# A change to a kernel

A Trainium2 kernel in raw Bass. Each change is traced through the code before it is run; then its result is given, and at the end why.

## The inputs

From the reference program:

~~~python
kernel_name = 'mk_hybrid_d1_jaxref_r8_ab92a6'
~~~

The reference program's inputs, by name, type and shape:

~~~text
L0_attn_a_x: float32 [8, 512, 128]
L0_attn_a_norm_w: float32 [128]
L0_attn_a_in_proj_W: float32 [128, 772]
L0_attn_a_conv_W: float32 [4, 512]
L0_attn_a_conv_b: float32 [512]
L0_attn_a_dt_bias: float32 [4]
L0_attn_a_A_log: float32 [4]
L0_attn_a_D: float32 [4]
L0_attn_a_gnorm_w: float32 [256]
L0_attn_a_zero_W: float32 [128, 256]
L0_attn_a_one_W: float32 [128, 256]
L0_attn_a_fusion_W: float32 [768, 128]
L0_attn_b_Wqkv_w: float32 [384, 128]
L0_attn_b_Wqkv_b: float32 [384]
L0_attn_b_out_w: float32 [128, 128]
L0_attn_b_out_b: float32 [128]
L0_attn_b_distance_decay: float32 [1]
L0_ffn_wqkv: float32 [2, 128, 1536]
L0_ffn_q_scale: float32 [2, 64]
L0_ffn_k_scale: float32 [2, 64]
L0_ffn_wo: float32 [2, 512, 128]
L0_ffn_ln_g: float32 [2, 128]
L0_ffn_ln_b: float32 [2, 128]
L0_ffn_w1: float32 [2, 128, 682]
L0_ffn_b1: float32 [2, 682]
L0_ffn_w2: float32 [2, 341, 128]
L0_ffn_b2: float32 [2, 128]
~~~

## The kernel

This version passes the check below. Parts that the changes do not touch are left out, as marked.

~~~python
import numpy as np
import concourse.bass as bass
from concourse import mybir
F32 = mybir.dt.float32
BF16 = mybir.dt.bfloat16
ALU = mybir.AluOpType
ACT = mybir.ActivationFunctionType
AX = mybir.AxisListType
P = 128
B, L = 8, 512
TPS = L // P
NT = B * TPS
# ... lines 13 to 32 left out
HA, DA = 16, 8
# ... lines 34 to 98 left out
def hybrid_block(nc, a, out):
    from contextlib import ExitStack
    ctx = ExitStack()
    with ctx:
# ... lines 103 to 107 left out
        bank = [ctx.enter_context(nc.psum_tensor(f"bank{i}", [P, 512], F32)) for i in range(8)]
        X = mem.take(NT, P)
        Y = mem.take(NT, P)
        tri = mem.take(4, P)
        ident, tri_le, tri_gt = tri[:, 0, :], tri[:, 1, :], tri[:, 2, :]
# ... lines 113 to 167 left out
        QC = mem.take(HA, L, dtype=BF16)
        KC = mem.take(HA, L, dtype=BF16)
        mem.at = max(mem.at, values_end)
        AV = mem.take(TPS, HA, 2 * DA)
        S = mem.take(4, TPS, L)
# ... lines 173 to 262 left out
        conv_begun, xy_added = sem("conv_begun"), sem("xy_added")
        blk_done, conv_step, z_done, dt_taken, z_copied = sem("blk_done"), sem("conv_step"), sem("z_done"), sem("dt_taken"), sem("z_copied")
# ... lines 265 to 270 left out
        gn_ready, gT_done, gT_ready, fuse_done, fuse_added = sem("gn_ready"), sem("gT_done"), sem("gT_ready"), sem("fuse_done"), sem("fuse_added")
# ... lines 272 to 294 left out
        def start_pool(pool):
# ... lines 296 to 302 left out
            nc.gpsimd.tensor_copy(ident_b[:, :], ident)
# ... lines 304 to 323 left out
        def prepare_pe(pe):
            pe.wait_ge(prep_w, 16 * PREP_LOADS)
            for i in range(4):
                last = nc.tensor.transpose(bank[0][:, i * P:(i + 1) * P], prep_in[:, i, :], ident)
# ... lines 328 to 391 left out
        def first_x(pe, q):
            for j in range(TPS):
                pe.wait_ge(y_in[j], (48 if j else 32) * (q + 1))
                nc.tensor.transpose(bank[1][:, j * P:(j + 1) * P], yq[:, j, :], ident).then_inc(xT_done, 1)
# ... lines 396 to 506 left out
        def transformer_pe(pe, call):
            def x_transpose(q, j, first):
# ... lines 509 to 511 left out
                nc.tensor.transpose(bank[1 if first else 2][:, j * P:(j + 1) * P], yq[:, j, :], ident).then_inc(xT_done, 1)
# ... lines 513 to 524 left out
            def qk_transpose_one(q, j, i):
                pe.wait_ge(roped_done, 8 * q + 2 * j + i + 5)
                for b in range(PAIRS):
                    last = nc.tensor.transpose(bank[5 + i][:, b * P:(b + 1) * P], roped[:, i, b * P:(b + 1) * P], ident)
# ... lines 529 to 532 left out
            def scores(q, j, written, ff_ahead=False):
# ... lines 534 to 539 left out
                for e in range(2):
# ... lines 541 to 544 left out
                    for half in range(2):
                        first = 1 if j == 0 and half == 0 else 0
                        nc.tensor.matmul(bank[3 + e][half * WIN:(half + 1) * WIN, :], ident_b[rows, rows],
                                         band_b[rows, first, :, :].rearrange("p b w -> p (b w)"),
                                         start=True, stop=False, skip_group_check=True)
                for b in range(PAIRS):
                    for e in range(2):
                        rows = slice(e * DH, (e + 1) * DH)
                        for half in range(2):
                            last = nc.tensor.matmul(bank[3 + e][half * WIN:(half + 1) * WIN, b * P:(b + 1) * P],
                                                    qT[rows, b, half * WIN:(half + 1) * WIN],
                                                    kT[rows, b, j * P + half * WIN:(j + 1) * P + half * WIN],
                                                    start=False, stop=(b == PAIRS - 1), skip_group_check=True)
                        if b == PAIRS - 1:
                            last.then_inc(sim_done, 1)
            def prob_transpose(q, j, e, more):
# ... lines 561 to 564 left out
                for b in range(PAIRS):
                    last = nc.tensor.transpose(bank[5 + e][:, b * P:(b + 1) * P], prob[:, e, b, :], ident)
                last.then_inc(pT_done, 1)
            def weigh_values(q, j):
# ... lines 569 to 572 left out
                for b in range(PAIRS):
                    for half, v in ((0, VA), (1, V)):
                        for e in range(2):
                            h = 2 * b + e
                            last = nc.tensor.matmul(bank[7][e * DH:(e + 1) * DH, b * P + half * WIN:b * P + (half + 1) * WIN],
                                                    v[:, j, h * DH:(h + 1) * DH], probT[:, e, b, half * WIN:(half + 1) * WIN],
                                                    start=True, stop=True, skip_group_check=True)
# ... lines 580 to 615 left out
            def ff_normed(q, first=False):
# ... lines 617 to 619 left out
                for j in range(TPS):
                    last = nc.tensor.transpose(bank[2][:, j * P:(j + 1) * P], fn[:, j, :], ident)
                last.then_inc(fnT_done, 1)
            def ff_up(q, i, odd, first=False):
# ... lines 624 to 631 left out
                for half in (1, 0):
                    to = bank[3 + 2 * ((odd + i) % 2) + half][0:n, :]
                    nc.tensor.matmul(to, w1[:, half * HID + at:half * HID + at + n], fnT[:, odd, :],
                                     start=True, stop=True).then_inc(up_done, 1)
            def ff_down(q, odd, to):
                pe.wait_ge(down_added, q)
                pe.wait_ge(hidden_ready, 3 * q + 5)
                for j in range(TPS):
                    for i in range(3):
                        last = nc.tensor.matmul(to[:, j * P:(j + 1) * P], hidden[:, odd, i, j * P:(j + 1) * P],
# ... lines 642 to 859 left out
        def transformer_dve(dve, call):
# ... lines 861 to 952 left out
            def ff_add(s, q, frm, last_layer):
# ... lines 954 to 956 left out
                to = X if last_layer else Y
                y = to[:, bass.ds(4 * s, TPS), :].rearrange("p o d -> p (o d)")
# ... lines 959 to 1087 left out
        def decayed_x(pe):
            pe.wait_ge(ln_ready, B * NORM_A + 1)
            for j in range(TPS):
                last = nc.tensor.transpose(bank[1][:, j * P:(j + 1) * P], Y[:, j, :], ident)
# ... lines 1092 to 1120 left out
        def decayed_combine(sp, t, half):
            heads = slice(half * HA // 2, (half + 1) * HA // 2)
            to = (QC, KC)[t]
            parts = parts_dram[t].rearrange("a (d h) n -> a d (h n)", d=DA)[:, :, half * HALF:(half + 1) * HALF]
            for x in range(PARTS):
                rows = to[x * PARTS * DA:(x + 1) * PARTS * DA, heads, :].rearrange("r h n -> r (h n)")
# ... lines 1127 to 1150 left out
        def decayed_pe(pe):
            def x_transpose(q):
                pe.wait_ge(a_staged, q)
                for j in range(TPS):
                    last = nc.tensor.transpose(bank[7][:, j * P:(j + 1) * P], aseq[:, j * P:(j + 1) * P], ident)
# ... lines 1156 to 1177 left out
            def turn(q, h, c):
# ... lines 1179 to 1181 left out
                for t in range(TPS):
                    last = nc.tensor.transpose(bank[SCORE_BANKS + (64 * q + 4 * h + c) % TURN_BANKS][:, t * P:(t + 1) * P], S[:, h % 4, t, c * P:(c + 1) * P], ident)
                last.then_inc(at_done, 1)
            def weigh(q, g, c):
# ... lines 1186 to 1190 left out
                for i in range(4):
                    last = nc.tensor.matmul(bank[6][32 * i:32 * i + 2 * DA, :], AV[:, c, 4 * g + i, :], AT[:, i, c, :],
                                            start=(c == 0), stop=(c == TPS - 1), skip_group_check=True)
                last.then_inc(av_out, 1)
            def untranspose(q, g):
                pe.wait_ge(aoT_ready, 4 * q + g + 1)
                for t in range(TPS):
                    last = nc.tensor.transpose(bank[6][:, t * P:(t + 1) * P], aoT[:, t * P:(t + 1) * P], ident)
                last.then_inc(ao_done, 1)
            def out_transpose(q, more, ahead):
# ... lines 1201 to 1205 left out
                for t in range(TPS):
                    last = nc.tensor.transpose(bank[7][:, t * P:(t + 1) * P], ao[:, t, :], ident)
# ... lines 1208 to 1314 left out
        def decayed_dve(dve):
# ... lines 1316 to 1328 left out
            def divide(q, g):
# ... lines 1330 to 1333 left out
                to = ao[:, :, 32 * g:32 * g + 32].rearrange("p t (i d) -> p t i d", d=DA)
                nc.vector.tensor_tensor(to, o[:, :, :, 0:DA], bc(ainv[:, :, :], 3, DA), ALU.mult).then_inc(ao_ready, 1)
# ... lines 1336 to 1396 left out
                        norm_rstd(pool, LN_START + LN_STEPS * NORM[1] + 1, 0, FIRST)
                    if more and h == 1:
                        stage(q + 1)
                    if more and h in (6, 8):
                        for step in range(3):
                            split_step(pool, q + 1, h // 2 - 3, step)
            for q in range(0, B - 2):
                sequence(q, True, True)
            sequence(B - 2, True, False, True)
            sequence(B - 1, False)
            pool.wait_ge(attn_w, (DEPTH + 1) * (16 * ATTN_LOADS))
            rope_table(0)
            rope_table(1)
            transformer_zeros(pool)
        def decayed_zeros_pool(pool):
            nc.gpsimd.memset(AV[:, :, :, :], 1.0)
        def mamba_load_sp(sp):
            def load(to, src):
                sp.dma_start(to, src).then_inc(mamba_w, 16)
            load(w_in, a["L0_attn_a_in_proj_W"])
            load(norm_w, a["L0_attn_a_norm_w"].rearrange("(i p) -> p i", p=P))
            for i in range(4):
                load(conv_w[:, i, :], a["L0_attn_a_conv_W"][:, i * P:(i + 1) * P].rearrange("k p -> p k"))
            load(conv_b, a["L0_attn_a_conv_b"].rearrange("(i p) -> p i", p=P))
        def norm_rms(pool, n, s, slot, count=TPS):
            pool.wait_ge(ln_rstd, n)
            hold(pool)
            r = rms_all[:, slot:slot + count]
            rstd = rstd_all[:, slot:slot + count]
            nc.gpsimd.tensor_tensor(r, rstd, rstd, ALU.mult).then_inc(rms_step, 1)
            pool.wait_ge(rms_step, 4 * n - 3)
            hold(pool)
            nc.gpsimd.tensor_tensor(r, r, mv_all[:, slot:slot + count, 1], ALU.mult).then_inc(rms_step, 1)
            pool.wait_ge(rms_step, 4 * n - 2)
            hold(pool)
            nc.gpsimd.tensor_scalar(r, r, EPS, None, ALU.add).then_inc(rms_step, 1)
            pool.wait_ge(rms_step, 4 * n - 1)
            hold(pool)
            nc.gpsimd.tensor_tensor(r2_all[:, bass.ds(4 * s, count)], r, minus_half[:, 0:count], ALU.pow).then_inc(rms_step, 1)
        def mamba_start_pool(pool):
            nc.gpsimd.memset(ones[:, :], 1.0)
            nc.gpsimd.memset(ones_l[:, :], 1.0)
            norm_rstd(pool, 1, 0, FIRST)
            norm_rms(pool, 1, 0, 0, FIRST)
        def mamba_start_pe(pe):
            pe.wait_ge(tri_in, 16)
            pe.wait_ge(fold_w, 16 * FOLD_LOADS)
            for i in range(4):
                last = nc.tensor.transpose(bank[0][:, i * P:(i + 1) * P], zero_one[:, i // 2, (i % 2) * P:(i % 2 + 1) * P], ident)
            last.then_inc(m_fold, 1)
        def mamba_load_act(act):
            def row(name):
                return a["L0_attn_a_" + name].rearrange("(o n) -> o n", o=1)
            act.dma_start(zero_one[:, 0, :], a["L0_attn_a_zero_W"]).then_inc(fold_w, 16)
            act.dma_start(zero_one[:, 1, :], a["L0_attn_a_one_W"]).then_inc(fold_w, 16)
            act.dma_start(fusion[:, :, :], a["L0_attn_a_fusion_W"].rearrange("(i p) n -> p i n", p=P)).then_inc(fold_w, 16)
            x = a["L0_attn_a_x"].rearrange("b (t p) d -> p (b t) d", p=P)
            act.dma_start(X[:, FIRST:NT, :], x[:, FIRST:NT, :]).then_inc(x_in[1], 16)
            act.dma_start(gnorm, a["L0_attn_a_gnorm_w"].rearrange("(i p) -> p i", p=P)).then_inc(mamba_v, 16)
            act.dma_start(dt_bias, row("dt_bias").to_broadcast([P, NH])).then_inc(mamba_v, 16)
            act.dma_start(a_neg, row("A_log").to_broadcast([P, NH])).then_inc(mamba_v, 16)
            act.dma_start(d_skip, row("D").to_broadcast([P, NH])).then_inc(mamba_v, 16)
        def mamba_start_act(act):
            nc.scalar.preload_act_table_set("natural_log_exp_and_others")
            act.wait_ge(m_fold, 1)
            nc.scalar.activation(zoT[:, :, :].rearrange("p i n -> p (i n)"), bank[0][:, :], ACT.Copy).then_inc(m_folded, 1)
        def mamba_start_dve(dve):
            dve.wait_ge(x_in[0], 16)
            norm_stats(dve, 1, 0, 0, FIRST)
            for s in range(2):
                norm_apply(dve, 1, s, 4 * s)
            dve.wait_ge(x_in[1], 16)
            norm_stats(dve, 2, 2, FIRST, NT - FIRST)
            dve.wait_ge(fold_w, 16 * FOLD_LOADS)
            dve.wait_ge(mamba_w, 16 * MAMBA_LOADS)
            dve.wait_ge(mamba_v, 16 * VECTOR_LOADS)
            nc.vector.tensor_scalar(a_neg, a_neg, A_LOG_MAX, None, ALU.min).then_inc(m_clip, 1)
            for i in range(2):
                last = nc.vector.tensor_scalar(fusion[:, i, :], fusion[:, i, :], gnorm[:, i:i + 1], None, ALU.mult)
            last.then_inc(m_clip, 1)
# ... lines 1477 to 1482 stand in the diff
                    last = nc.tensor.transpose(bank[1][:, j * P:(j + 1) * P], mseq[:, j, :], ident)
                last.then_inc(mxT_done, 1)
            def project(r, odd, b, to):
                if b == 0:
                    pe.wait_ge(xnT_ready, r + 1)
                nc.tensor.matmul(to[:, :], w_in[:, DI + b * P:DI + (b + 1) * P], xnT[:, odd, :],
                                 start=True, stop=True).then_inc(blk_done, 1)
            def project_z(r, odd, b, to):
                x = xnT[:, odd, b * P:(b + 1) * P]
                nc.tensor.matmul(to[:, 0:DI], x, w_in[:, 0:DI], start=True, stop=True)
                return nc.tensor.matmul(to[:, DI:NZ], x, w_in[:, 2 * DI + 2 * DS:2 * DI + 2 * DS + NH],
                                        start=True, stop=True)
            def project_linear(r, odd, b, to):
                tok = slice(b * P, (b + 1) * P)
                if b == 0:
                    pe.wait_ge(cum_ready, r + 1)
                nc.tensor.matmul(to[:, LIN:LIN + P], xnT[:, odd, tok], folded[:, 0, :], start=True, stop=False)
                return nc.tensor.matmul(to[:, LIN:LIN + P], cumT[:, odd, tok], folded[:, 1, :], start=False, stop=True)
            def produce(q, odd, j, more, more2, first=False, block=True, rows=True):
                r, b = (q + 1, j + 1) if j < 3 else (q + 2, 0)
                has_z, has_linear = (more if j < 3 else more2), more
                if has_z and block:
                    pe.wait_ge(conv_step, 3 if first else 12 * r + 3 * b)
                    project(r, 1 - odd if j < 3 else odd, b, bank[0])
                if has_linear and rows:
                    pe.wait_ge(z_copied, 4 * r + b)
                    if has_z:
                        last = project_z(r, 1 - odd if j < 3 else odd, b, bank[1])
                    last = project_linear(q + 1, 1 - odd, j, bank[1])
                    last.then_inc(z_done, 1)
            def tile_a(q, odd, j):
                n = 4 * q + j
                tok = slice(j * P, (j + 1) * P)
                if j < 2:
                    pe.wait_ge(xc_ready, 2 * q + j + 1)
                pe.wait_ge(xt_ready, n + 1)
                for i in range(3):
                    last = nc.tensor.transpose(bank[2][:, i * P:(i + 1) * P], xc[:, odd, i, tok], ident)
                last.then_inc(mt_done, 1)
                pe.wait_ge(mm_ready, n + 1)
                pe.wait_ge(arep_ready, n + 1)
                for i, w in enumerate((tri_le, tri_gt, ones[:, :])):
                    nc.tensor.matmul(bank[4][:, i * NH:(i + 1) * NH], w, da[:, odd, j, :], start=True, stop=True)
                nc.tensor.matmul(bank[4][:, P:2 * P], xc[:, odd, 2, tok], xc[:, odd, 3, tok],
                                 start=True, stop=True).then_inc(cumg_done, 1)
            def tile_seg(q, j):
                pe.wait_ge(lt_ready, 4 * q + j + 1)
                nc.tensor.matmul(bank[3][:, :], tri_gt, arep[:, j % 2, :, :].rearrange("p h t -> p (h t)"), start=True, stop=False)
                nc.tensor.matmul(bank[3][:, :], ident_b, causal_b[:, :, :].rearrange("p h t -> p (h t)"),
                                 start=False, stop=True).then_inc(seg_done, 1)
            def tile_b(q, odd, j):
                n = 4 * q + j
                tok = slice(j * P, (j + 1) * P)
                pe.wait_ge(mm_ready, n + 2)
                pe.wait_ge(xdt_ready, n + 1)
                pe.wait_ge(mixed, n + 1)
                for h in range(NH):
                    last = nc.tensor.matmul(bank[5][:, h * HD:(h + 1) * HD], MT[:, j % 2, h, :], xdt[:, j % 2, h * HD:(h + 1) * HD],
                                            start=True, stop=True)
                if j:
                    last = nc.tensor.matmul(bank[6][:, 0:DI], xc[:, odd, 3, tok], state[:, :], start=True, stop=True)
                if j < TPS - 1:
                    pe.wait_ge(xw_ready, n + 1)
                    last = nc.tensor.matmul(bank[6][:, DI:2 * DI], xt[:, j % 2, 2 * P:3 * P], xw[:, j % 2, :], start=True, stop=True)
                last.then_inc(y_done, 1)
            def tile_c(q, j):
                n = 4 * q + j
                pe.wait_ge(gn_ready, n + 1)
                pe.wait_ge(gT_ready, n + 1)
                pe.wait_ge(fuse_added, n + 1)
                for i in range(2):
                    last = nc.tensor.transpose(bank[7][:, i * P:(i + 1) * P], gnormed[:, j % 2, i * P:(i + 1) * P], ident)
                last.then_inc(gT_done, 1)
            def tile_d(q, j):
                pe.wait_ge(gT_ready, 4 * q + j + 2)
                for i in range(2):
                    last = nc.tensor.matmul(bank[7][:, DI:DI + P], gT[:, j % 2, i, :], fusion[:, i, :], start=(i == 0), stop=(i == 1))
                last.then_inc(fuse_done, 1)
            def sequence(q, odd, before, more, more2):
                for j in range(TPS):
                    one, two = back(q, odd, j, 1), back(q, odd, j, 2)
                    tile_a(q, odd, j)
                    if j == 3 and more2:
                        pe.wait_ge(z_copied, 4 * q + 8)
                        x_transpose(q + 2)
                    tile_seg(q, j)
# ... lines 1569 to 1578 stand in the diff
                        pe.wait_ge(conv_step, 12 * B)
                        prepare_pe(pe)
                    if q == B - 1 and j == 1:
                        pe.wait_ge(dt_taken, 4 * B + 1)
                        first_x(pe, 0)
# ... lines 1584 to 1589 stand in the diff
                for i in range(2):
                    last = nc.tensor.matmul(bank[7][:, w * P:(w + 1) * P], zoT[:, 2 * w + i, :], fusion[:, 2 + 2 * w + i, :],
                                            start=(i == 0), stop=(i == 1))
            last.then_inc(m_fold, 1)
            pe.wait_ge(mamba_w, 16 * MAMBA_LOADS)
            for b, i in enumerate((0, 2, 3, 4)):
                project(0, 0, b, bank[i])
            pe.wait_ge(m_folded, 2)
            for b, i in enumerate((1, 5, 6, 7)):
                last = project_z(0, 0, b, bank[i])
# ... lines 1600 to 1605 stand in the diff
            pe.wait_ge(init_done, 2)
            pe.wait_ge(m_clip, 2)
            sequence(0, 0, False, True, True)
            for s in range(0, (B - 4) // 2):
                sequence(2 * s + 1, 1, True, True, True)
                sequence(2 * s + 2, 0, True, True, True)
            sequence(B - 3, 1, True, True, True)
            sequence(B - 2, 0, True, True, False)
            sequence(B - 1, 1, True, False, False)
            tile_b(B - 1, 1, TPS - 1)
            pe.wait_ge(xt_ready, 4 * B + 1)
            first_v(pe, 0, 0)
            first_qk(pe, 0, 1)
            tile_c(B - 1, TPS - 2)
            tile_d(B - 1, TPS - 2)
            first_v(pe, 0, 1)
            tile_c(B - 1, TPS - 1)
            tile_d(B - 1, TPS - 1)
        def mamba_act(act):
            def take_xnT(r, odd):
                act.wait_ge(mxT_done, r + 1)
                nc.scalar.activation(xnT[:, odd, :], bank[1][:, :], ACT.Copy, scale=norm_w).then_inc(xnT_ready, 1)
            def begin_conv(r, b, frm, first=False):
                act.wait_ge(blk_done, 4 * r + b + 1)
                if b == 0 and not first:
                    act.wait_ge(xc_ready, 2 * r)
                nc.scalar.activation(conv[:, b, :], frm[:, :], ACT.Identity, scale=conv_w[:, b, CONV - 1:CONV],
                                     bias=conv_b[:, b:b + 1]).then_inc(conv_begun, 1)
            def take_z(r, b, frm, first=False):
                act.wait_ge(dt_taken, 4 * r + b + 1)
                if b == 0 and not first:
                    act.wait_ge(zs_ready, r)
                nc.scalar.activation(zraw[:, b, :], frm[:, 0:DI], ACT.Copy).then_inc(z_copied, 1)
            def softplus(r):
                act.wait_ge(dt_step, 6 * r + 3)
                nc.scalar.activation(dt_neg[:, :, :], dt_neg[:, :, :], ACT.Exp).then_inc(act_dt, 1)
                act.wait_ge(act_dt, 2 * r + 1)
                nc.scalar.activation(dt_neg[:, :, :], dt_neg[:, :, :], ACT.Ln, bias=1.0).then_inc(act_dt, 1)
            def silus(r, odd):
                act.wait_ge(conv_step, 12 * r + 12)
                nc.scalar.activation(xc[:, odd, :, 0:P], conv[:, :, 0:P], ACT.Silu).then_inc(xc_ready, 1)
                nc.scalar.activation(xc[:, odd, :, P:L], conv[:, :, P:L], ACT.Silu).then_inc(xc_ready, 1)
                nc.scalar.activation(zs[:, odd, :, :], zraw[:, :, :], ACT.Silu).then_inc(zs_ready, 1)
            def tile_a(q, j):
                n = 4 * q + j
                act.wait_ge(mt_done, n + 1)
                nc.scalar.activation(xt[:, j % 2, :], bank[2][:, 0:3 * P], ACT.Copy).then_inc(xt_ready, 1)
                if j == 0:
                    nc.scalar.preload_act_table_set("natural_log_exp_and_others")
                act.wait_ge(cumg_done, n + 1)
                nc.scalar.activation(ew[:, j % 2, :, :].rearrange("p i h -> p (i h)"), bank[4][:, 0:3 * NH], ACT.Exp).then_inc(ew_ready, 1)
                act.wait_ge(seg_done, n + 1)
                nc.scalar.activation(LT[:, :, :].rearrange("p h t -> p (h t)"), bank[3][:, :], ACT.Exp).then_inc(lt_ready, 1)
            def tile_square(q, j):
                n = 4 * q + j
                act.wait_ge(g_ready, n + 1)
                nc.scalar.activation(gsq[:, :], gated[:, j % 2, :], ACT.Square, accum_out=gss[:, j % 2, :]).then_inc(gss_done, 1)
            def tile_gT(q, j):
                act.wait_ge(gT_done, 4 * q + j + 1)
                nc.scalar.activation(gT[:, j % 2, :, :].rearrange("p i t -> p (i t)"), bank[7][:, 0:2 * P], ACT.Copy).then_inc(gT_ready, 1)
            def sequence(q, odd, before, more, more2):
                for j in range(TPS):
                    two = back(q, odd, j, 2)
                    if more:
                        begin_conv(q + 1, j, bank[0])
                        take_z(q + 1, j, bank[1])
                    if before or j > 1:
                        tile_square(two[0], two[2])
                    if j == 3 and more2:
                        take_xnT(q + 2, odd)
                    if j == 3 and more:
                        softplus(q + 1)
                    tile_a(q, j)
                    if before or j > 1:
                        tile_gT(two[0], two[2])
                    if q == B - 1 and j == 1:
                        prepare_act(act)
                    if q == B - 1 and j == 3:
                        first_squares(act, 0, 0)
                if more:
                    silus(q + 1, 1 - odd)
            act.wait_ge(mamba_w, 16 * MAMBA_LOADS)
            take_xnT(0, 0)
            act.wait_ge(m_fold, 2)
            nc.scalar.activation(folded[:, :, :].rearrange("p i n -> p (i n)"), bank[7][:, 0:2 * P], ACT.Copy).then_inc(m_folded, 1)
            for b, i in enumerate((0, 2, 3, 4)):
                begin_conv(0, b, bank[i], True)
            act.wait_ge(m_clip, 1)
            nc.scalar.activation(a_neg, a_neg, ACT.Exp).then_inc(m_folded, 1)
            for b, i in enumerate((1, 5, 6, 7)):
                take_z(0, b, bank[i], True)
            take_xnT(1, 1)
            softplus(0)
            silus(0, 0)
            sequence(0, 0, False, True, True)
            for s in range(0, (B - 4) // 2):
                sequence(2 * s + 1, 1, True, True, True)
                sequence(2 * s + 2, 0, True, True, True)
            sequence(B - 3, 1, True, True, True)
            sequence(B - 2, 0, True, True, False)
# ... lines 1706 to 1715 left out
        def mamba_dve(dve):
# ... lines 1717 to 1719 left out
            def convolve(r, b, frm, taps):
                steps = Steps(dve, conv_step, 12)
# ... lines 1722 to 1772 left out
            def tile_c(q, j):
                n = 4 * q + j
                dve.wait_ge(grs_done, n + 1)
                nc.vector.tensor_scalar(gnormed[:, j % 2, :], gated[:, j % 2, :], gss[:, j % 2, :], None, ALU.mult).then_inc(gn_ready, 1)
# ... lines 1777 to 1780 left out
            def sequence(q, odd, before, more, more2, more3=False, norm_next=False):
                for j in range(TPS):
                    one, two = back(q, odd, j, 1), back(q, odd, j, 2)
# ... lines 1784 to 1787 left out
                    if before or j > 1:
                        tile_c(two[0], two[2])
# ... lines 1790 to 1795 left out
                    if j == 3 and more2:
                        cumulate(q + 2, odd)
                    tile_a(q, j)
                    if before or j > 1:
                        tile_d(two[0], two[2])
# ... lines 1801 to 1838 left out
            tile_c(B - 1, TPS - 2)
            first_sums(dve, 0, 0)
            tile_d(B - 1, TPS - 2)
            tile_c(B - 1, TPS - 1)
# ... lines 1843 to 1846 left out
        def mamba_pool(pool):
# ... lines 1848 to 1873 left out
            def spread(q, odd, j):
                nc.gpsimd.tensor_tensor(arep[:, j % 2, :, :], bc(tri_le, 1, NH), bc(da[:, odd, j, :], 2, P), ALU.mult).then_inc(arep_ready, 1)
# ... lines 1876 to 1902 left out
            def sequence(q, odd, before, more, more2, more3=False, norm_next=False):
                for j in range(TPS):
                    one, two = back(q, odd, j, 1), back(q, odd, j, 2)
                    if j == 3 and more:
                        split_steps(q + 1)
                    if before or j > 1:
                        tile_scale(two[0], two[2])
# ... lines 1910 to 1920 left out
                    if more2 and j == 0:
                        stage(q + 2, False)
                    if more2 and j == 1:
# ... lines 1924 to 2035 left out
~~~

## The check

Each version is built for the chip and then run in the instruction-level simulator with its race detector on. The run must end, and the outputs must be finite and agree with the reference within bounds. A version can fail by a data race, a semaphore race, a deadlock, NaN or inf, wrong values, a read of memory that it has not written, or a refusal by the build. The simulator fills memory that was never written with NaN and refuses most reads of bytes that still belong to an earlier tile.

## Change 1, to the kernel above

~~~diff
--- before.py
+++ after.py
@@ -1477,6 +1477,9 @@
         def back(q, odd, j, lag):
             return (q, odd, j - lag) if j >= lag else (q - 1, 1 - odd, j - lag + TPS)
         def mamba_pe(pe):
+            def keep_busy(n, to):
+                for k in range(n):
+                    nc.tensor.matmul(to, ident, tri_le, start=True, stop=True, skip_group_check=True)
             def x_transpose(r):
                 pe.wait_ge(m_staged, r + 1)
                 for j in range(TPS):
@@ -1569,10 +1572,14 @@
                     if before or j:
                         tile_b(*one)
                     if j == 0:
+                        if not more2:
+                            keep_busy(5, bank[2][:, 3 * P:4 * P])
                         produce(q, odd, j, more, more2, block=False)
                     if before or j > 1:
                         tile_c(two[0], two[2])
                     produce(q, odd, j, more, more2, rows=j > 0)
+                    if not more:
+                        keep_busy(3, bank[2][:, 3 * P:4 * P])
                     if before or j > 1:
                         tile_d(two[0], two[2])
                     if q == B - 1 and j == 0:
@@ -1584,6 +1591,7 @@
                     if q == B - 1 and j == 2:
                         pe.wait_ge(wT_copied, 1)
                         first_qk(pe, 0, 0)
+            keep_busy(9, bank[6][:, 0:P])
             x_transpose(0)
             pe.wait_ge(m_folded, 1)
             for w in range(2):
@@ -1600,6 +1608,7 @@
                 if b:
                     last = project_linear(0, 0, b - 1, bank[i])
                 last.then_inc(z_done, 1)
+            keep_busy(10, bank[0][:, 0:P])
             pe.wait_ge(z_copied, 4)
             x_transpose(1)
             produce(-1, 1, 3, True, True, True)
~~~

### Trace

1. The hunks in order:
 - Hunk 1 adds `keep_busy(n, to)`: n matmuls with `ident` stationary and `tri_le` moving, no wait and no increment.
 - Hunk 2 calls it at `j == 0` when `not more2`, 5 times, then 3 times per tile when `not more`, both into `bank[2][:, 384:512]`.
 - Hunk 3 runs 9 into `bank[6][:, 0:128]` before `x_transpose(0)`.
 - Hunk 4 runs 10 into `bank[0][:, 0:128]` after the first projections, ahead of `pe.wait_ge(z_copied, 4)`.
 - No semaphore count changes.

2. Legality. `tri` comes from `mem.take(4, P)`, so each operand is [128,128]; it is the source of existing transposes and of `tri_le` matmuls. The output is 128 fp32 columns, 512 bytes inside one bank, and TensorE may write PSUM. `mamba_start_pe` has `pe.wait_ge(tri_in, 16)`, and the transposes there already use `ident`. The operands hold.

3. Hunk 3, bank 6. Could anything be reading bank 6 that early? The next printed user is `project_z(0, 0, b, bank[i])` with i = 6, on TensorE, with its own `start=True`. The Trainium skill states that matmuls start and complete in program order, so this overwrite is ordered. In the printed start code ACT reads only bank 0. Hunk 3 closes.

4. Hunk 4, bank 0. The last writer is `project(0, 0, 0, bank[0])`, which raises `blk_done` to 1. Its readers are ACT, `begin_conv(0, 0, bank[0], True)`, over all 512 columns, and apparently the tap steps of `convolve(r, b, frm, taps)` on DVE. Is PE held until they finish?
 - PE's waits after that projection are `m_folded` 2, and `cum_ready` 1 within `project_linear(0, 0, 0, ...)`.
 - ACT raises `m_folded` for zoT (1), for `folded` (2), and for the `a_neg` exp (3). The second comes immediately before the `begin_conv` loop, so value 2 orders nothing after the bank 0 read.

5. Which wait did guard bank 0? The next writer was `produce(-1, 1, 3, True, True, True)`: r = 1, b = 0, with `pe.wait_ge(conv_step, 3 if first else 12 * r + 3 * b)`, so `conv_step` 3, block 0's three steps. That wait stands after `keep_busy(10, ...)`, as does `z_copied` 4, which by ACT's program order would follow all four `begin_conv` calls. The ten matmuls precede both.

6. Could `cum_ready` 1 supply the order? Its producer, `cumulate`, and the DVE prologue are left out. It would have to come after block 0's tap steps to do so. Nothing printed makes it so. On the printed lines, TensorE writes columns 0–127 of bank 0 while ACT or DVE can still read the projection there. If the write wins, convolution block 0 gets `tri_le` values as well.

7. Hunk 2, bank 2, first at q = 6, j = 0, n = 24. `tile_a` waits `xt_ready` 25. The final `xt_ready` wait of 4*B+1 against 32 ACT copies implies one initial increment, so 25 means the copy of tile 23 is done. The transposes then raise `mt_done` to 25 and ACT begins reading `bank[2][:, 0:3 * P]` for tile 24.
 - PE goes on through `mm_ready` 25, `arep_ready` 25, and `lt_ready` 25, which must mean the previous LT, since LT of tile 24 needs `seg_done` 25.
 - `tile_b` for tile 23 waits `xdt_ready` 24 and `mixed` 24. None visibly follows ACT's copy of tile 24.

8. Do disjoint columns save it? Columns 384–511 are written, 0–383 read. The Trainium skill says a TensorE write and a ScalarE read on one bank and quadrant collide even at disjoint columns, and that guarding must be by bank and quadrant, not by address. All four quadrants are shared here.

9. The 3-call site, q = 7, j = 2, n = 30. Before it comes `tile_c` for tile 28, waiting `gn_ready` 29, `gT_ready` 29, `fuse_added` 29. ACT's `tile_square` of tile 28 precedes its `tile_a` of tile 30, so `gn_ready` does not imply the bank 2 copy. The wait that does, `gT_ready` 30 in `tile_d`, stands after `keep_busy(3)`, because ACT runs `tile_gT` after `tile_a`. Same exposure.

10. Weighing. No count changes, so neither a hang nor a semaphore race follows, and the operands are legal. The first fault met is expected at bank 0 in the prologue, where the write passes ahead of the `conv_step` 3 guard; the bank 2 conflicts come later. Wrong convolution values would be the consequence, but the race detector should report the unordered access first. What remains open is whether the unseen `cum_ready` and `mixed` producers order these accesses by chance. The forecast is a data race.

Verdict before the run: it fails with a data race (chance of passing: 21 in 100).

### Result

The version failed with a data race.

~~~text
PsumBankConflict: PSUM bank conflict (core 0): PE WRITE(bank0) and the earlier Activation READ(bank0) both use PSUM bank 0, partitions 0-31, and nothing orders them: the earlier instruction is Activation instruction #12 and engine PE is only synchronized with Activation instructions through #11.
Prior Instruction I-18620 : ACT Activation wait:S[blk_done]>=1 out=[dt.float32@store_set+21248:[[52000, 128], [1, 512]]] in=[dt.float32@bank0_set:[[512, 128], [1, 512]], dt.float32@store_set+32040:[[52000, 128], [1, 1]], dt.float32@store_set+32027:[[52000, 128], [1, 1]], 0] func=ActivationFunctionType.Identity  update:S[conv_begun]++1
Current Instruction I-1496 :  PE Matmult out=[dt.float32@bank0_set:[[512, 128], [1, 128]]] in=[dt.float32@store_set+8320:[[52000, 128], [1, 128]], dt.float32@store_set+8192:[[52000, 128], [1, 128]]] start_tensor_calc=True stop_tensor_calc=True tile_size=(128, 128) tile_position=(0, 0) 
~~~

## Trying a fix

Steps 4 and 5 found it: PE matmul I-1496 is `keep_busy(10, ...)`, and Activation #12, I-18620, is `begin_conv`'s bank 0 read; PE knows Activation only through #11. Bank 1 after `z_copied` 4 is free. Steps 7 to 9's bank 2 calls need an ordered bank or place too.

~~~diff
--- before.py
+++ after.py
@@ -1574,13 +1574,14 @@
                     if j == 0:
                         if not more2:
-                            keep_busy(5, bank[2][:, 3 * P:4 * P])
+                            pe.wait_ge(fuse_added, 4 * two[0] + two[2] + 1)
+                            keep_busy(5, bank[7][:, 3 * P:4 * P])
                         produce(q, odd, j, more, more2, block=False)
                     if before or j > 1:
                         tile_c(two[0], two[2])
                     produce(q, odd, j, more, more2, rows=j > 0)
+                    if before or j > 1:
+                        tile_d(two[0], two[2])
                     if not more:
                         keep_busy(3, bank[2][:, 3 * P:4 * P])
-                    if before or j > 1:
-                        tile_d(two[0], two[2])
                     if q == B - 1 and j == 0:
                         pe.wait_ge(conv_step, 12 * B)
@@ -1609,6 +1610,6 @@
                     last = project_linear(0, 0, b - 1, bank[i])
                 last.then_inc(z_done, 1)
-            keep_busy(10, bank[0][:, 0:P])
             pe.wait_ge(z_copied, 4)
+            keep_busy(10, bank[1][:, 0:P])
             x_transpose(1)
             produce(-1, 1, 3, True, True, True)
~~~

`z_copied` 4 already guards `x_transpose(1)` into bank 1. `fuse_added` at the count `tile_c` uses, after the previous `tile_d`'s `gT_ready`, frees bank 7. The three matmuls now follow `tile_d`, whose `gT_ready` wait places them after ACT's bank 2 copy. No increment changes. The earlier `fuse_added` wait could deadlock only if left-out DVE code needs the following `produce`, which is unlikely; an unseen reader is the other risk. Chance of passing: 88 in 100.

The patched version passed the check.

The run confirms all three placements together, none of them alone, and the patched version was not run on a chip. The patch cures the fault with real order. It gives up overlap: the ten matmuls no longer fill the `z_copied` wait, nor the three the `gT_ready` wait in `tile_d`, and at `j == 0` with q = 6 the `fuse_added` wait now also holds back `produce`. That this cannot deadlock was a likelihood about left-out DVE lines; the passing run met no deadlock.

## Why change 1 failed

The rule that decides the case stands in the Trainium skill's PSUM page: a TensorE write and a ScalarE read of one bank and quadrant must be ordered, whatever columns they touch.

Before the change, the `z_copied` 4 wait ahead of `x_transpose(1)` and the `conv_step` 3 wait in `produce` stood ahead of the next write to bank 0, and ACT passes `z_copied` 4 only after all four `begin_conv` calls.

On a chip (not run) an overlap would raise `PSUM_COLLISION` and spoil the data, and an early write would replace columns 0–127 of the projection.

The trace in hindsight. The forecast was right, by the true cause. Steps 4 and 5 decided it, and both hold.

Step 6 left the hidden `cum_ready` producer open; the message settles that it gave PE no order past the ACT instruction before the read. The DVE reader in steps 4 and 6 rests on left-out lines, and the message does not show it.

Steps 7 to 9 named a second fault in bank 2. Their counts hold (25 for tile 24, `gT_ready` 30 against the copy of tile 30), but the failing run stopped earlier, so no run showed that fault. The patched version has neither exposure: the five matmuls go to bank 7 after `fuse_added`, and the three stay in bank 2 but follow `tile_d` and its `gT_ready` wait.

To carry over. When filler matmuls are inserted into a live PSUM bank, check that the waits ahead of them on the PE queue put them after every earlier read of that bank by another engine, and compare by bank and quadrant rather than by columns.
